# A change to a kernel

A Trainium2 kernel in Tile for eight cores. Each change is traced through the code before it is run; then its result is given, and at the end why.

## The inputs

From the reference program:

~~~python
kernel_name = 'mk_sandwich_d1_jaxref_r4_ffcc90'
~~~

The reference program's inputs, by name, type and shape, before any split over the cores:

~~~text
L0_attn_x: bfloat16 [4, 512, 512]
L0_attn_wq: bfloat16 [2048, 512]
L0_attn_wk: bfloat16 [512, 512]
L0_attn_wv: bfloat16 [512, 512]
L0_attn_wo: bfloat16 [512, 2048]
L0_attn_q_norm_w: bfloat16 [2048]
L0_attn_k_norm_w: bfloat16 [512]
L0_ffn_gate_w: bfloat16 [1408, 512]
L0_ffn_up_w: bfloat16 [1408, 512]
L0_ffn_down_w: bfloat16 [512, 1408]
L0_ffn_gate_s: bfloat16 [1408]
L0_ffn_up_s: bfloat16 [1408]
L0_ffn_down_s: bfloat16 [512]
~~~

## The kernel

This version passes the check below.

~~~python
import numpy as np
import concourse.bass as bass
import concourse.tile as tile
from concourse import mybir
from concourse.masks import make_identity
BF = mybir.dt.bfloat16
F32 = mybir.dt.float32
ALU = mybir.AluOpType
ACT = mybir.ActivationFunctionType
GROUPS = [list(range(8))]
JS = ("core_a", "core_b")
ALL = ("core_a", "core_b", "hbm")
NH = 32
ND = 4
NV = NH - ND
def decay_tables():
    s = np.arange(128)[:, None, None]
    off = np.array([0, 128, 256])[None, :, None]
    slope = (2.0 ** (-0.25 * np.arange(ND, NH)))[None, None, :]
    return np.exp(slope * (s - off - 64.0)).astype(np.float32)
def input_shard_spec():
    return {
        "L0_attn_x": (JS, None, None),
        "L0_attn_wq": (JS, "hbm"),
        "L0_attn_wk": (JS, "hbm"),
        "L0_attn_wv": (JS, "hbm"),
        "L0_attn_wo": ("hbm", JS),
        "L0_ffn_gate_w": (ALL, None),
        "L0_ffn_up_w": (ALL, None),
        "L0_ffn_gate_s": (ALL,),
        "L0_ffn_up_s": (ALL,),
        "L0_ffn_down_w": (ALL, None),
        "L0_ffn_down_s": (ALL,),
    }
def kernel(tc, ins, outs):
    nc = tc.nc
    out = outs[0]
    X = ins["L0_attn_x"]
    par = nc.sync.partition_id() % 2
    with (
        tc.sbuf_pool(name="const", bufs=1) as cp,
        tc.sbuf_pool(name="work", bufs=4) as wp,
        tc.psum_pool(name="ps", bufs=4) as pp,
    ):
        def bank(dtype=F32, cols=512, tag="s"):
            return pp.tile([128, cols], dtype, name="ps" + tag, tag=tag, bufs=4 if tag == "s" else 2)
        ident = cp.tile([128, 128], BF, name="ident")
        make_identity(nc, ident[:])
        ones = cp.tile([128, 128], BF, name="ones")
        nc.vector.memset(ones[:], 1.0)
        mhalf = cp.tile([128, 4], F32, name="mhalf")
        nc.vector.memset(mhalf[:], -0.5)
        half = cp.tile([128, 1], BF, name="half")
        nc.vector.memset(half[:], 0.5)
        wk_n = cp.tile([128, 256], BF, name="wk_n")
        nc.scalar.dma_start(out=wk_n[:], in_=ins["L0_attn_wk"][:, :])
        xs = cp.tile([128, 4, 512], BF, name="xs")
        nc.sync.dma_start(
            out=xs[:, 0:3, :],
            in_=X[0, bass.ds((1 - par) * 128, 384), :].rearrange("(t p) d -> p t d", p=128),
        )
        wq_n = cp.tile([128, 4, 256], BF, name="wq_n")
        wq_v = ins["L0_attn_wq"].rearrange("(h r d) m -> h d r m", h=2, r=4)
        for h in range(2):
            nc.scalar.dma_start(out=wq_n[64 * h:64 * h + 64], in_=wq_v[h])
        nc.sync.dma_start(out=xs[:, 3, :], in_=X[0, bass.ds(par * 128, 128), :])
        wv_n = cp.tile([128, 256], BF, name="wv_n")
        nc.scalar.dma_start(out=wv_n[:], in_=ins["L0_attn_wv"][:, :])
        table = nc.inline_tensor(
            np.stack([np.zeros((128, 1)), np.ones((128, 1))]).astype(np.float32), name="parity"
        )
        flag = cp.tile([128, 1], F32, name="flag")
        nc.sync.dma_start(
            out=flag[:], in_=table[bass.ds(par, 1), :, :].rearrange("a p o -> (a p) o")
        )
        ftab = nc.inline_tensor(decay_tables(), name="decays")
        fac = cp.tile([128, 3, NV], F32, name="fac")
        nc.sync.dma_start(out=fac[:], in_=ftab[:, :, :])
        wo_n = cp.tile([128, 2, 512], BF, name="wo_n")
        nc.scalar.dma_start(
            out=wo_n[:], in_=ins["L0_attn_wo"].rearrange("(t p) c -> p t c", p=128)
        )
        gun, sbc = [], []
        for nm in ("gate", "up"):
            w = ins[f"L0_ffn_{nm}_w"]
            t = cp.tile([128, 2, 512], BF, name=f"{nm}n")
            nc.sync.dma_start(out=t[:, 0], in_=w[0:128, :])
            nc.sync.dma_start(out=t[0:48, 1], in_=w[128:176, :])
            c = cp.tile([128, 176], BF, name=f"{nm}c")
            nc.sync.dma_start(out=c[:], in_=ins[f"L0_ffn_{nm}_s"].rearrange("(o p) -> o p", o=1).to_broadcast([128, 176]))
            gun.append(t)
            sbc.append(c)
        dn = cp.tile([64, 1408], BF, name="dn")
        nc.sync.dma_start(out=dn[:], in_=ins["L0_ffn_down_w"][:, :])
        dc = cp.tile([128, 64], BF, name="dc")
        nc.sync.dma_start(out=dc[:], in_=ins["L0_ffn_down_s"].rearrange("(o p) -> o p", o=1).to_broadcast([128, 64]))
        qn = cp.tile([32, 2, 64], BF, name="qn")
        kn = cp.tile([8, 2, 64], BF, name="kn")
        for i in range(2):
            nc.scalar.dma_start(
                out=qn[:, i, :], in_=ins["L0_attn_q_norm_w"].rearrange("(h d) -> h d", d=64)
            )
            nc.scalar.dma_start(
                out=kn[:, i, :], in_=ins["L0_attn_k_norm_w"].rearrange("(h d) -> h d", d=64)
            )
        sk = cp.tile([128, 256], BF, name="sk")
        sq = cp.tile([128, 1024], BF, name="sq")
        sv = cp.tile([128, 256], BF, name="sv")
        so = cp.tile([128, 1024], BF, name="so")
        sgu = cp.tile([128, 8, 176], BF, name="sgu")
        sd = cp.tile([128, 704], BF, name="sd")
        gk = cp.tile([128, 8, 256], BF, name="gk", tag="gk")
        gq = cp.tile([128, 8, 1024], BF, name="gq", tag="gq")
        gv = cp.tile([128, 8, 256], BF, name="gv", tag="gv")
        go = cp.tile([128, 8, 1024], BF, name="go")
        ggu = cp.tile([128, 8, 8, 176], BF, name="ggu")
        gd = cp.tile([128, 8, 704], BF, name="gd")
        pt = bank(BF, 1024)
        for k in range(2):
            nc.tensor.transpose(pt[:, 128 * k:128 * k + 128], wk_n[:, 128 * k:128 * k + 128], ident[:])
        nc.vector.tensor_copy(sk[:], pt[:, 0:256])
        pt = bank(BF, 1024)
        for k in range(2):
            for r in range(4):
                o = (4 * k + r) * 128
                nc.tensor.transpose(pt[:, o:o + 128], wq_n[:, r, 128 * k:128 * k + 128], ident[:])
        nc.vector.tensor_copy(sq[:, 0:512], pt[:, 0:512])
        nc.scalar.copy(sq[:, 512:1024], pt[:, 512:1024])
        pt = bank(BF, 1024)
        for k in range(2):
            nc.tensor.transpose(pt[:, 128 * k:128 * k + 128], wv_n[:, 128 * k:128 * k + 128], ident[:])
        nc.scalar.copy(sv[:], pt[:, 0:256])
        pt = bank(BF, 1024)
        for r in range(4):
            for t in range(2):
                o = (2 * r + t) * 128
                nc.tensor.transpose(pt[:, o:o + 128], wo_n[:, t, 128 * r:128 * r + 128], ident[:])
        nc.scalar.copy(so[:], pt[:])
        for i in range(2):
            pt = bank(BF, 1024)
            for lo, n in ((0, 128), (128, 48)):
                for k in range(4):
                    nc.tensor.transpose(
                        pt[:, k * 176 + lo:k * 176 + lo + n],
                        gun[i][0:n, lo // 128, 128 * k:128 * k + 128], ident[0:n, 0:n])
            pv = pt[:, 0:704].rearrange("p (k f) -> p k f", k=4)
            sb = sbc[i][:].unsqueeze(1).to_broadcast([128, 4, 176])
            if i == 0:
                nc.vector.tensor_tensor(sgu[:, 0:4, :], pv, sb, op=ALU.mult)
            else:
                nc.vector.scalar_tensor_tensor(sgu[:, 4:8, :], pv, 0.5, sb, op0=ALU.mult, op1=ALU.mult)
        pt = bank(BF, 1024)
        for m in range(11):
            nc.tensor.transpose(
                pt[:, 64 * m:64 * m + 64], dn[:, 128 * m:128 * m + 128], ident[0:64, 0:64]
            )
        nc.vector.tensor_tensor(
            sd[:].rearrange("p (m f) -> p m f", m=11), pt[:, 0:704].rearrange("p (m f) -> p m f", m=11),
            dc[:].unsqueeze(1).to_broadcast([128, 11, 64]), op=ALU.mult)
        pieces = [(gk, sk), (gq, sq), (gv, sv), (go, so), (ggu, sgu), (gd, sd)]
        with tc.collective(
            replica_groups=GROUPS, shared_outs=[g[:] for g, _ in pieces], sems=len(pieces)
        ) as cc:
            for (g, s), sem in zip(pieces, cc.sems):
                if g is ggu:
                    cc.remote_dma_broadcast_einops(g[:], s[:], remote_sem=sem, repeat="R p k f -> S p k R f")
                else:
                    cc.remote_dma_broadcast_einops(g[:], s[:], remote_sem=sem, repeat="R p f -> S p R f")
            for (g, s), sem in zip(pieces, cc.sems):
                cc.wait_inc(sem, 16, acquire=[g[:]])
        dist = cp.tile([128, 3, 128], F32, name="dist")
        nc.gpsimd.iota(dist[:], [[128, 3], [1, 128]], base=0, channel_multiplier=-1,
                       allow_small_or_imprecise_dtypes=True)
        nc.gpsimd.affine_select(out=dist[:], in_=dist[:], pattern=[[128, 3], [1, 128]], base=0,
                                channel_multiplier=-1, compare_op=ALU.is_ge, fill=1.0e6)
        nc.gpsimd.affine_select(out=dist[:], in_=dist[:], pattern=[[-128, 3], [-1, 128]], base=256,
                                channel_multiplier=1, compare_op=ALU.is_ge, fill=1.0e6)
        dec = cp.tile([128, 4, ND, 128], BF, name="dec")
        for h in range(ND):
            nc.scalar.activation(dec[:, 0:3, h, :], dist[:], ACT.Exp, scale=-(2.0 ** (-0.25 * h)))
        frep = cp.tile([128, 4, NV, 65], BF, name="frep", tag="frep")
        for u in range(3):
            nc.scalar.copy(frep[:, u], fac[:, u, :].unsqueeze(2).to_broadcast([128, NV, 65]))
        nc.vector.tensor_scalar(dec[:, 3], dec[:, 1], flag[:], None, op0=ALU.mult)
        nc.vector.tensor_scalar(frep[:, 3], frep[:, 1], flag[:], None, op0=ALU.mult)
        wcol = cp.tile([128, 4, 4], F32, name="wcol")
        pt = bank(BF, 1024)
        nc.tensor.transpose(pt[:, 0:32], qn[:].rearrange("h i d -> h (i d)"), ident[0:32, 0:32])
        nc.tensor.transpose(pt[:, 32:40], kn[:].rearrange("h i d -> h (i d)"), ident[0:8, 0:8])
        knt = cp.tile([128, 8], F32, name="knt")
        nc.vector.tensor_scalar(knt[:], pt[:, 32:40], 0.125, None, op0=ALU.mult)
        for h in range(2):
            sl = slice(64 * h, 64 * h + 64)
            qv = pt[sl, 0:32].rearrange("p (j h r) -> p j h r", j=4, h=2)[:, :, h, :]
            kv = knt[sl].rearrange("p (j h) -> p j h", h=2)[:, :, h:h + 1].to_broadcast([64, 4, 4])
            nc.vector.tensor_tensor(wcol[sl], qv, kv, op=ALU.mult)
        def stats(src, n, nm, eps):
            st = cp.tile([128, n, 6], F32, name=f"st{nm}")
            mv = cp.tile([128, n, 2], F32, name=f"mv{nm}")
            rs = cp.tile([128, n], F32, name=f"rs{nm}")
            for i in range(n):
                nc.vector.bn_stats(st[:, i, :], src[i])
                nc.vector.bn_aggr(mv[:, i, :], st[:, i, :])
            nc.vector.tensor_scalar(rs[:], mv[:, :, 1], eps, None, op0=ALU.add)
            nc.gpsimd.tensor_tensor(rs[:], rs[:], mhalf[:, 0:n], op=ALU.pow)
            return mv, rs
        st1 = cp.tile([128, 4, 6], F32, name="st1")
        mv1 = cp.tile([128, 4, 2], F32, name="mv1")
        nm1 = cp.tile([128, 4], F32, name="nm1")
        hT = cp.tile([128, 4, 512], BF, name="hT")
        for i in range(4):
            nc.vector.bn_stats(st1[:, i, :], xs[:, i, :])
            nc.vector.bn_aggr(mv1[:, i, :], st1[:, i, :])
            hn = wp.tile([128, 512], BF, name="hn", bufs=3)
            if i < 3:
                nc.vector.tensor_scalar(nm1[:, i:i + 1], mv1[:, i, 0:1], -1.0, None, op0=ALU.mult)
                nc.scalar.activation(hn[:], xs[:, i, :], ACT.Identity, bias=nm1[:, i:i + 1])
            else:
                nc.vector.tensor_scalar(hn[:], xs[:, i, :], mv1[:, i, 0:1], None, op0=ALU.subtract)
            pt = bank(BF, 1024)
            for k in range(4):
                nc.tensor.transpose(pt[:, 128 * k:128 * k + 128], hn[:, 128 * k:128 * k + 128], ident[:])
            nc.vector.tensor_copy(
                hT[:, :, 128 * i:128 * i + 128], pt[:, 0:512].rearrange("p (k t) -> p k t", k=4)
            )
        rs1 = cp.tile([128, 4], F32, name="rs1")
        ev1 = cp.tile([128, 4], F32, name="ev1")
        nc.vector.tensor_scalar(rs1[:], mv1[:, :, 1], 1e-5, None, op0=ALU.add)
        nc.vector.tensor_scalar(ev1[:], rs1[:], 1e-6, None, op0=ALU.mult)
        nc.gpsimd.tensor_tensor(rs1[:], rs1[:], mhalf[:], op=ALU.pow)
        blk = cp.tile([128, 2], BF, name="blk")
        nc.vector.memset(blk[:], 0.0)
        for h in range(2):
            nc.vector.memset(blk[64 * h:64 * h + 64, h:h + 1], 1.0)
        kT = cp.tile([128, 4, 512], BF, name="kT")
        ksq = cp.tile([128, 4, 512], BF, name="ksq", tag="C")
        for j in range(4):
            ps = bank()
            for kt in range(4):
                nc.tensor.matmul(
                    ps[:], lhsT=gk[:, 2 * j + kt // 2, 128 * (kt % 2):128 * (kt % 2) + 128],
                    rhs=hT[:, kt, :], start=kt == 0, stop=kt == 3)
            nc.scalar.activation(ksq[:, j, :], ps[:], ACT.Square)
            nc.vector.tensor_copy(kT[:, j, :], ps[:])
        hk = bank(tag="O")
        for t in range(4):
            for j in range(4):
                c = (t * 4 + j) * 2
                nc.tensor.matmul(hk[:, c:c + 2], lhsT=ksq[:, j, 128 * t:128 * t + 128],
                                 rhs=blk[:], start=True, stop=True)
        rk = cp.tile([128, 4], F32, name="rk")
        nc.vector.reduce_sum(rk[:], hk[:, 0:32].rearrange("p (t c) -> p t c", t=4),
                             axis=mybir.AxisListType.X)
        nc.vector.scalar_tensor_tensor(rk[:], rk[:], 1.0 / 512, ev1[:], op0=ALU.mult, op1=ALU.add)
        nc.gpsimd.tensor_tensor(rk[:], rk[:], mhalf[:], op=ALU.pow)
        qT = [[None] * 4 for _ in range(2)]
        def make_q(qt):
            qsq = cp.tile([128, 4, 512], BF, name=f"qsq{qt}", tag="A")
            qw = cp.tile([128, 4, 512], BF, name=f"qw{qt}", tag="B")
            hs = bank(tag="O")
            for j in range(4):
                ps = bank(tag="f")
                for r in range(4):
                    for kt in range(4):
                        o = ((kt % 2) * 4 + r) * 128
                        nc.tensor.matmul(
                            ps[:, 128 * r:128 * r + 128], lhsT=gq[:, 2 * j + kt // 2, o:o + 128],
                            rhs=hT[:, kt, 256 + 128 * qt:384 + 128 * qt], start=kt == 0, stop=kt == 3)
                nc.scalar.activation(qsq[:, j, :], ps[:], ACT.Square)
                nc.vector.tensor_tensor(
                    qw[:, j, :].rearrange("p (r t) -> p r t", r=4), ps[:].rearrange("p (r t) -> p r t", r=4),
                    wcol[:, j, :].unsqueeze(2).to_broadcast([128, 4, 128]), op=ALU.mult)
                for r in range(4):
                    c = (4 * j + r) * 2
                    nc.tensor.matmul(hs[:, c:c + 2], lhsT=qsq[:, j, 128 * r:128 * r + 128],
                                     rhs=blk[:], start=True, stop=True)
            rq = cp.tile([128, 1], F32, name=f"rq{qt}")
            nc.vector.reduce_sum(rq[:], hs[:, 0:32], axis=mybir.AxisListType.X)
            nc.vector.scalar_tensor_tensor(rq[:], rq[:], 1.0 / 2048, ev1[:, 2 + qt:3 + qt],
                                           op0=ALU.mult, op1=ALU.add)
            nc.gpsimd.tensor_tensor(rq[:], rq[:], mhalf[:, 0:1], op=ALU.pow)
            dg = cp.tile([128, 128], BF, name=f"dg{qt}")
            nc.vector.tensor_scalar(dg[:], ident[:], rq[:], None, op0=ALU.mult)
            sp = bank(tag="O")
            nc.tensor.matmul(sp[:, 0:128], lhsT=ones[:], rhs=dg[:], start=True, stop=True)
            rqb = cp.tile([128, 128], BF, name=f"rqb{qt}")
            nc.vector.tensor_copy(rqb[:], sp[:, 0:128])
            for j in range(4):
                t = cp.tile([128, 512], BF, name=f"qT{qt}{j}")
                nc.vector.tensor_tensor(
                    t[:].rearrange("p (r t) -> p r t", r=4),
                    qw[:, j, :].rearrange("p (r t) -> p r t", r=4),
                    rqb[:].unsqueeze(1).to_broadcast([128, 4, 128]), op=ALU.mult)
                qT[qt][j] = t
        V = [cp.tile([128, 8, 65], BF, name=f"V{i}") for i in range(4)]
        for i in range(4):
            nc.gpsimd.memset(V[i][:, :, 64:65], 1.0)
        gv_v = gv[:].rearrange("p (j x) f -> p j x f", x=2)
        def make_v(i):
            ps = bank(tag="f")
            for kt in range(4):
                nc.tensor.matmul(
                    ps[:], lhsT=hT[:, kt, 128 * i:128 * i + 128],
                    rhs=gv_v[:, :, kt // 2, 128 * (kt % 2):128 * (kt % 2) + 128],
                    start=kt == 0, stop=kt == 3)
            nc.scalar.activation(V[i][:, :, 0:64], ps[:].rearrange("p (g d) -> p g d", g=8),
                                 ACT.Copy, scale=rs1[:, i:i + 1])
        def scale_v(slot, u):
            t = cp.tile([128, NV, 65], BF, name=f"vd{slot}{u}")
            n = NV // 4
            nc.vector.tensor_tensor(
                t[:].rearrange("p (g r) d -> p g r d", r=4),
                V[slot][:, ND // 4:8, :].unsqueeze(2).to_broadcast([128, n, 4, 65]),
                frep[:, u].rearrange("p (g r) d -> p g r d", r=4), op=ALU.mult)
            return t
        UNITS = (((0, 2), (1, 1), (2, 0)), ((3, 0), (0, 3)))
        aT_all = cp.tile([128, 2, 16, 128], BF, name="aT")
        a_t = [cp.tile([128, 2048], BF, name=f"a{qt}", tag=("gk", "gv")[qt]) for qt in range(2)]
        aT = [aT_all[:, qt] for qt in range(2)]
        def attention(qt):
            vd = [scale_v(slot, u) for slot, u in UNITS[qt]]
            for j in range(4):
                probs = [[], []]
                for n, (slot, u) in enumerate(UNITS[qt]):
                    es = []
                    for h in range(2):
                        sl = slice(64 * h, 64 * h + 64)
                        ps = bank()
                        nc.tensor.matmul(
                            ps[:], lhsT=kT[sl, j, 128 * slot:128 * slot + 128],
                            rhs=qT[qt][j][sl, :], start=True, stop=True)
                        es.append(ps)
                    for h in range(2):
                        g = 2 * j + h
                        p = wp.tile([128, 512], BF, name="p", bufs=12)
                        nc.scalar.activation(p[:], es[h][:], ACT.Exp, scale=rk[:, slot:slot + 1])
                        if 4 * g < ND:
                            nc.vector.tensor_tensor(
                                p[:], p[:], dec[:, u, 4 * g:4 * g + 4, :].rearrange("p r t -> p (r t)"),
                                op=ALU.mult)
                        elif u in (0, 2):
                            sgn = 1 if u == 0 else -1
                            pv = p[:].rearrange("p (r t) -> p r t", r=4)
                            nc.gpsimd.affine_select(
                                out=pv, in_=pv, pattern=[[0, 4], [sgn, 128]], base=0,
                                channel_multiplier=-sgn, compare_op=ALU.is_ge, fill=0.0)
                        probs[h].append(p)
                for h in range(2):
                    g = 2 * j + h
                    O = bank(tag="O")
                    for r in range(4):
                        for n, (slot, u) in enumerate(UNITS[qt]):
                            head = 4 * g + r
                            rhs = V[slot][:, g, :] if head < ND else vd[n][:, head - ND, :]
                            nc.tensor.matmul(
                                O[:, 65 * r:65 * r + 65], lhsT=probs[h][n][:, 128 * r:128 * r + 128],
                                rhs=rhs, start=n == 0, stop=n == len(UNITS[qt]) - 1)
                    Ov = O[:, 0:260].rearrange("p (r c) -> p r c", c=65)
                    rc = wp.tile([128, 4, 1], F32, name="rc", bufs=3)
                    nc.vector.reciprocal(rc[:], Ov[:, :, 64:65])
                    nc.vector.tensor_tensor(
                        a_t[qt][:, 256 * g:256 * g + 256].rearrange("p (r d) -> p r d", r=4),
                        Ov[:, :, 0:64], rc[:].to_broadcast([128, 4, 64]), op=ALU.mult)
                pt = bank(BF, 1024, tag="f")
                for i in range(4):
                    nc.tensor.transpose(pt[:, 128 * i:128 * i + 128],
                                        a_t[qt][:, 512 * j + 128 * i:512 * j + 128 * i + 128], ident[:])
                nc.vector.tensor_copy(aT[qt][:, 4 * j:4 * j + 4, :],
                                      pt[:, 0:512].rearrange("p (i t) -> p i t", i=4))
        go_v = go[:].rearrange("p s (r f) -> p s r f", r=4)
        ggu_v = ggu[:].rearrange("p k s f -> p k (s f)")
        x1 = cp.tile([128, 2, 512], F32, name="x1", tag="C")
        fin = cp.tile([128, 2, 512], BF, name="fin", tag="T2")
        hd = cp.tile([128, 2, 11, 128], BF, name="hd", tag="frep")
        def mean_rstd(src, nm):
            st = cp.tile([128, 6], F32, name=f"st{nm}")
            mv = cp.tile([128, 2], F32, name=f"mv{nm}")
            rs = cp.tile([128, 1], F32, name=f"rs{nm}")
            nc.vector.bn_stats(st[:], src)
            nc.vector.bn_aggr(mv[:], st[:])
            nc.vector.tensor_scalar(rs[:], mv[:, 1:2], 1e-5, None, op0=ALU.add)
            nc.gpsimd.tensor_tensor(rs[:], rs[:], mhalf[:, 0:1], op=ALU.pow)
            return mv[:, 0:1], rs[:]
        def add_norm(dst, src, add, nm):
            m, rs = mean_rstd(src, nm)
            t = wp.tile([128, 512], F32, name="t", bufs=2)
            nc.vector.tensor_scalar(t[:], src, m, None, op0=ALU.subtract)
            nc.vector.scalar_tensor_tensor(dst, t[:], rs, add, op0=ALU.mult, op1=ALU.add)
        h2T = [cp.tile([128, 4, 128], BF, name=f"h2T{qt}") for qt in range(2)]
        def proj(qt):
            y = bank(tag="f")
            for i in range(16):
                nc.tensor.matmul(y[:], lhsT=aT[qt][:, i, :],
                                 rhs=go_v[:, 2 * (i // 4):2 * (i // 4) + 2, i % 4, :],
                                 start=i == 0, stop=i == 15)
            add_norm(x1[:, qt, :], y[:], xs[:, 2 + qt, :], f"2{qt}")
            m, rs = mean_rstd(x1[:, qt, :], f"3{qt}")
            hn = wp.tile([128, 512], BF, name="hn", bufs=3)
            nc.vector.tensor_scalar(hn[:], x1[:, qt, :], m, None, op0=ALU.subtract)
            dg = cp.tile([128, 128], BF, name=f"dh{qt}")
            nc.vector.tensor_scalar(dg[:], ident[:], rs, None, op0=ALU.mult)
            pt = bank(tag="f")
            for k in range(4):
                nc.tensor.matmul(pt[:, 128 * k:128 * k + 128], lhsT=hn[:, 128 * k:128 * k + 128],
                                 rhs=dg[:], start=True, stop=True)
            nc.vector.tensor_copy(h2T[qt][:], pt[:].rearrange("p (k t) -> p k t", k=4))
        def ffn(qt):
            for m0 in range(0, 11, 2):
                n = min(2, 11 - m0)
                ps = bank(tag="f")
                for gu in range(2):
                    for e in range(n):
                        for k in range(4):
                            o = (2 * gu + e) * 128
                            nc.tensor.matmul(
                                ps[:, o:o + 128],
                                lhsT=ggu_v[:, 4 * gu + k, 128 * (m0 + e):128 * (m0 + e) + 128],
                                rhs=h2T[qt][:, k, :], start=k == 0, stop=k == 3)
                th = wp.tile([128, 256], F32, name="th", bufs=3)
                c = 128 * n
                nc.scalar.activation(th[:, 0:c], ps[:, 0:c], ACT.Tanh, scale=0.5)
                nc.vector.scalar_tensor_tensor(th[:, 0:c], th[:, 0:c], 1.0, ps[:, 0:c],
                                               op0=ALU.add, op1=ALU.mult)
                nc.vector.tensor_tensor(
                    hd[:, qt, m0:m0 + n, :].rearrange("p m t -> p (m t)"), th[:, 0:c],
                    ps[:, 256:256 + c], op=ALU.mult)
            y = bank(tag="f")
            for m in range(11):
                nc.tensor.matmul(y[:], lhsT=hd[:, qt, m, :],
                                 rhs=gd[:, :, 64 * m:64 * m + 64], start=m == 0, stop=m == 10)
            add_norm(fin[:, qt, :], y[:], x1[:, qt, :], f"4{qt}")
        make_q(0)
        for i in range(3):
            make_v(i)
        attention(0)
        make_q(1)
        make_v(3)
        attention(1)
        proj(0)
        proj(1)
        ffn(0)
        ffn(1)
        allo = cp.tile([128, 2, 8, 512], BF, name="allo", tag="gq")
        with tc.collective(replica_groups=GROUPS, shared_outs=[allo[:]], sems=2) as cc:
            for qt in range(2):
                cc.remote_dma_broadcast_einops(
                    allo[:, qt], fin[:, qt, :], remote_sem=cc.sems[qt], repeat="R p f -> S p R f")
            for qt in range(2):
                cc.wait_inc(cc.sems[qt], 16, acquire=[allo[:, qt]])
        al_v = allo[:].rearrange("p q (j x) f -> p q j x f", x=2)
        for qt in range(2):
            for x in range(2):
                row = (3 - x) * 128 if qt == 0 else x * 128
                eng = nc.sync if x == 0 else nc.scalar
                eng.dma_start(out=out[:, row:row + 128, :].rearrange("j p f -> p j f"),
                              in_=al_v[:, qt, :, x, :])
~~~

## The check

Each version is built for the chip and then run in the instruction-level simulator with its race detector on. The run must end, and the outputs must be finite and agree with the reference within bounds. A version can fail by a data race, a semaphore race, a deadlock, NaN or inf, wrong values, a read of memory that it has not written, or a refusal by the build. The simulator fills memory that was never written with NaN and refuses most reads of bytes that still belong to an earlier tile. Tile gives a tile its slot at its first write; tiles of one tag take their slots in the order in which the code first writes them, while other ready work may be reordered; a deadlock over slots is found when the kernel is built.

## Change 1, to the kernel above

~~~diff
--- before.py
+++ after.py
@@ -9,6 +9,7 @@
 ACT = mybir.ActivationFunctionType
 GROUPS = [list(range(8))]
 JS = ("core_a", "core_b")
+ENG = mybir.EngineType
 ALL = ("core_a", "core_b", "hbm")
 NH = 32
 ND = 4
@@ -50,8 +51,8 @@
         nc.vector.memset(ones[:], 1.0)
         mhalf = cp.tile([128, 4], F32, name="mhalf")
         nc.vector.memset(mhalf[:], -0.5)
-        half = cp.tile([128, 1], BF, name="half")
-        nc.vector.memset(half[:], 0.5)
+        warm = cp.tile([128, 1], F32, name="warm")
+        nc.scalar.activation(warm[:], mhalf[:, 0:1], ACT.Exp)
         wk_n = cp.tile([128, 256], BF, name="wk_n")
         nc.scalar.dma_start(out=wk_n[:], in_=ins["L0_attn_wk"][:, :])
         xs = cp.tile([128, 4, 512], BF, name="xs")
@@ -66,6 +67,35 @@
         nc.sync.dma_start(out=xs[:, 3, :], in_=X[0, bass.ds(par * 128, 128), :])
         wv_n = cp.tile([128, 256], BF, name="wv_n")
         nc.scalar.dma_start(out=wv_n[:], in_=ins["L0_attn_wv"][:, :])
+        wo_n = cp.tile([128, 2, 512], BF, name="wo_n")
+        nc.scalar.dma_start(
+            out=wo_n[:], in_=ins["L0_attn_wo"].rearrange("(t p) c -> p t c", p=128)
+        )
+        qn = cp.tile([32, 2, 64], BF, name="qn")
+        kn = cp.tile([8, 2, 64], BF, name="kn")
+        nc.sync.dma_start(
+            out=qn[:], in_=ins["L0_attn_q_norm_w"].rearrange("(h o d) -> h o d", o=1, d=64)
+            .to_broadcast([32, 2, 64]))
+        nc.sync.dma_start(
+            out=kn[:], in_=ins["L0_attn_k_norm_w"].rearrange("(h o d) -> h o d", o=1, d=64)
+            .to_broadcast([8, 2, 64]))
+        gun, sbc = [], []
+        for nm in ("gate", "up"):
+            t = cp.tile([88, 2, 512], BF, name=f"{nm}n")
+            nc.sync.dma_start(out=t[:], in_=ins[f"L0_ffn_{nm}_w"].rearrange("(t p) d -> p t d", t=2))
+            c = cp.tile([128, 176], BF, name=f"{nm}c")
+            nc.sync.dma_start(
+                out=c[:], in_=ins[f"L0_ffn_{nm}_s"].rearrange("(o p) -> o p", o=1).to_broadcast([128, 176]))
+            gun.append(t)
+            sbc.append(c)
+        dn = cp.tile([64, 1408], BF, name="dn")
+        nc.sync.dma_start(out=dn[:], in_=ins["L0_ffn_down_w"][:, :])
+        dc = cp.tile([128, 64], BF, name="dc")
+        nc.sync.dma_start(
+            out=dc[:], in_=ins["L0_ffn_down_s"].rearrange("(o p) -> o p", o=1).to_broadcast([128, 64]))
+        ftab = nc.inline_tensor(decay_tables(), name="decays")
+        fac = cp.tile([128, 3, NV], F32, name="fac")
+        nc.sync.dma_start(out=fac[:], in_=ftab[:, :, :])
         table = nc.inline_tensor(
             np.stack([np.zeros((128, 1)), np.ones((128, 1))]).astype(np.float32), name="parity"
         )
@@ -73,36 +103,6 @@
         nc.sync.dma_start(
             out=flag[:], in_=table[bass.ds(par, 1), :, :].rearrange("a p o -> (a p) o")
         )
-        ftab = nc.inline_tensor(decay_tables(), name="decays")
-        fac = cp.tile([128, 3, NV], F32, name="fac")
-        nc.sync.dma_start(out=fac[:], in_=ftab[:, :, :])
-        wo_n = cp.tile([128, 2, 512], BF, name="wo_n")
-        nc.scalar.dma_start(
-            out=wo_n[:], in_=ins["L0_attn_wo"].rearrange("(t p) c -> p t c", p=128)
-        )
-        gun, sbc = [], []
-        for nm in ("gate", "up"):
-            w = ins[f"L0_ffn_{nm}_w"]
-            t = cp.tile([128, 2, 512], BF, name=f"{nm}n")
-            nc.sync.dma_start(out=t[:, 0], in_=w[0:128, :])
-            nc.sync.dma_start(out=t[0:48, 1], in_=w[128:176, :])
-            c = cp.tile([128, 176], BF, name=f"{nm}c")
-            nc.sync.dma_start(out=c[:], in_=ins[f"L0_ffn_{nm}_s"].rearrange("(o p) -> o p", o=1).to_broadcast([128, 176]))
-            gun.append(t)
-            sbc.append(c)
-        dn = cp.tile([64, 1408], BF, name="dn")
-        nc.sync.dma_start(out=dn[:], in_=ins["L0_ffn_down_w"][:, :])
-        dc = cp.tile([128, 64], BF, name="dc")
-        nc.sync.dma_start(out=dc[:], in_=ins["L0_ffn_down_s"].rearrange("(o p) -> o p", o=1).to_broadcast([128, 64]))
-        qn = cp.tile([32, 2, 64], BF, name="qn")
-        kn = cp.tile([8, 2, 64], BF, name="kn")
-        for i in range(2):
-            nc.scalar.dma_start(
-                out=qn[:, i, :], in_=ins["L0_attn_q_norm_w"].rearrange("(h d) -> h d", d=64)
-            )
-            nc.scalar.dma_start(
-                out=kn[:, i, :], in_=ins["L0_attn_k_norm_w"].rearrange("(h d) -> h d", d=64)
-            )
         sk = cp.tile([128, 256], BF, name="sk")
         sq = cp.tile([128, 1024], BF, name="sq")
         sv = cp.tile([128, 256], BF, name="sv")
@@ -115,74 +115,110 @@
         go = cp.tile([128, 8, 1024], BF, name="go")
         ggu = cp.tile([128, 8, 8, 176], BF, name="ggu")
         gd = cp.tile([128, 8, 704], BF, name="gd")
-        pt = bank(BF, 1024)
-        for k in range(2):
-            nc.tensor.transpose(pt[:, 128 * k:128 * k + 128], wk_n[:, 128 * k:128 * k + 128], ident[:])
-        nc.vector.tensor_copy(sk[:], pt[:, 0:256])
-        pt = bank(BF, 1024)
-        for k in range(2):
-            for r in range(4):
-                o = (4 * k + r) * 128
-                nc.tensor.transpose(pt[:, o:o + 128], wq_n[:, r, 128 * k:128 * k + 128], ident[:])
-        nc.vector.tensor_copy(sq[:, 0:512], pt[:, 0:512])
-        nc.scalar.copy(sq[:, 512:1024], pt[:, 512:1024])
-        pt = bank(BF, 1024)
-        for k in range(2):
-            nc.tensor.transpose(pt[:, 128 * k:128 * k + 128], wv_n[:, 128 * k:128 * k + 128], ident[:])
-        nc.scalar.copy(sv[:], pt[:, 0:256])
-        pt = bank(BF, 1024)
-        for r in range(4):
+        st1 = cp.tile([128, 4, 6], F32, name="st1")
+        mv1 = cp.tile([128, 4, 2], F32, name="mv1")
+        nm1 = cp.tile([128, 4], F32, name="nm1")
+        hT = cp.tile([128, 4, 512], BF, name="hT")
+        rs1 = cp.tile([128, 4], F32, name="rs1")
+        ev1 = cp.tile([128, 4], F32, name="ev1")
+        kT = cp.tile([128, 4, 512], BF, name="kT")
+        ksq = cp.tile([128, 4, 512], BF, name="ksq", tag="C")
+        blk = cp.tile([128, 2], BF, name="blk")
+        nc.vector.memset(blk[:], 0.0)
+        for h in range(2):
+            nc.vector.memset(blk[64 * h:64 * h + 64, h:h + 1], 1.0)
+        rk = cp.tile([128, 4], F32, name="rk")
+        pieces = [(gk, sk), (gq, sq), (gv, sv), (go, so), (ggu, sgu), (gd, sd)]
+        with (
+            tc.collective(
+                replica_groups=GROUPS, shared_outs=[g[:] for g, _ in pieces], sems=len(pieces)
+            ) as cc,
+            tc.manual_schedule(engines={ENG.PE, ENG.DVE, ENG.Activation}),
+        ):
+            def gather(n):
+                g, src = pieces[n]
+                cc.remote_dma_broadcast_einops(
+                    g[:], src[:], remote_sem=cc.sems[n],
+                    repeat="R p k f -> S p k R f" if g is ggu else "R p f -> S p R f")
+                cc.wait_inc(cc.sems[n], 16, acquire=[g[:]])
+            def transposes(blocks):
+                pt = bank(BF, 1024)
+                for o, src in blocks:
+                    p, n = src.shape[0], src.shape[1]
+                    nc.tensor.transpose(pt[0:n, o:o + p], src, ident[0:p, 0:p])
+                return pt
+            pt = transposes([(128 * k, wk_n[:, 128 * k:128 * k + 128]) for k in range(2)])
+            nc.vector.tensor_copy(sk[:], pt[:, 0:256])
+            gather(0)
+            for k in range(2):
+                pt = transposes([(128 * r, wq_n[:, r, 128 * k:128 * k + 128]) for r in range(4)])
+                if k == 0:
+                    nc.vector.tensor_copy(sq[:, 0:512], pt[:, 0:512])
+                else:
+                    nc.scalar.copy(sq[:, 512:1024], pt[:, 0:512])
+            gather(1)
+            pt = transposes([(128 * k, wv_n[:, 128 * k:128 * k + 128]) for k in range(2)])
+            nc.scalar.copy(sv[:], pt[:, 0:256])
+            gather(2)
+            hn = []
+            for i in range(4):
+                hn.append(wp.tile([128, 512], BF, name="hn", bufs=4))
+            def flip(i):
+                pt = transposes([(128 * k, hn[i][:, 128 * k:128 * k + 128]) for k in range(4)])
+                copy = nc.vector.tensor_copy if i > 1 else nc.scalar.copy
+                copy(hT[:, :, 128 * i:128 * i + 128], pt[:, 0:512].rearrange("p (k t) -> p k t", k=4))
+            for i in range(4):
+                nc.vector.bn_stats(st1[:, i, :], xs[:, i, :])
+                nc.vector.bn_aggr(mv1[:, i, :], st1[:, i, :])
+                if i < 3:
+                    nc.vector.tensor_scalar(nm1[:, i:i + 1], mv1[:, i, 0:1], -1.0, None, op0=ALU.mult)
+                    nc.scalar.activation(hn[i][:], xs[:, i, :], ACT.Identity, bias=nm1[:, i:i + 1])
+                else:
+                    nc.vector.tensor_scalar(hn[i][:], xs[:, i, :], mv1[:, i, 0:1], None, op0=ALU.subtract)
+            for i in range(4):
+                flip(i)
+            nc.vector.tensor_scalar(rs1[:], mv1[:, :, 1], 1e-5, None, op0=ALU.add)
+            nc.vector.tensor_scalar(ev1[:], rs1[:], 1e-6, None, op0=ALU.mult)
+            nc.gpsimd.tensor_tensor(rs1[:], rs1[:], mhalf[:], op=ALU.pow)
             for t in range(2):
-                o = (2 * r + t) * 128
-                nc.tensor.transpose(pt[:, o:o + 128], wo_n[:, t, 128 * r:128 * r + 128], ident[:])
-        nc.scalar.copy(so[:], pt[:])
-        for i in range(2):
-            pt = bank(BF, 1024)
-            for lo, n in ((0, 128), (128, 48)):
-                for k in range(4):
-                    nc.tensor.transpose(
-                        pt[:, k * 176 + lo:k * 176 + lo + n],
-                        gun[i][0:n, lo // 128, 128 * k:128 * k + 128], ident[0:n, 0:n])
-            pv = pt[:, 0:704].rearrange("p (k f) -> p k f", k=4)
-            sb = sbc[i][:].unsqueeze(1).to_broadcast([128, 4, 176])
-            if i == 0:
-                nc.vector.tensor_tensor(sgu[:, 0:4, :], pv, sb, op=ALU.mult)
-            else:
-                nc.vector.scalar_tensor_tensor(sgu[:, 4:8, :], pv, 0.5, sb, op0=ALU.mult, op1=ALU.mult)
-        pt = bank(BF, 1024)
-        for m in range(11):
-            nc.tensor.transpose(
-                pt[:, 64 * m:64 * m + 64], dn[:, 128 * m:128 * m + 128], ident[0:64, 0:64]
-            )
-        nc.vector.tensor_tensor(
-            sd[:].rearrange("p (m f) -> p m f", m=11), pt[:, 0:704].rearrange("p (m f) -> p m f", m=11),
-            dc[:].unsqueeze(1).to_broadcast([128, 11, 64]), op=ALU.mult)
-        pieces = [(gk, sk), (gq, sq), (gv, sv), (go, so), (ggu, sgu), (gd, sd)]
-        with tc.collective(
-            replica_groups=GROUPS, shared_outs=[g[:] for g, _ in pieces], sems=len(pieces)
-        ) as cc:
-            for (g, s), sem in zip(pieces, cc.sems):
-                if g is ggu:
-                    cc.remote_dma_broadcast_einops(g[:], s[:], remote_sem=sem, repeat="R p k f -> S p k R f")
+                pt = transposes([(256 * r + 128 * t, wo_n[:, t, 128 * r:128 * r + 128]) for r in range(4)])
+                nc.scalar.copy(
+                    so[:].rearrange("p (r t f) -> p r t f", r=4, t=2)[:, :, t, :],
+                    pt[:, 0:1024].rearrange("p (r t f) -> p r t f", r=4, t=2)[:, :, t, :])
+            gather(3)
+            for j in range(4):
+                ps = bank()
+                for kt in range(4):
+                    nc.tensor.matmul(
+                        ps[:], lhsT=gk[:, 2 * j + kt // 2, 128 * (kt % 2):128 * (kt % 2) + 128],
+                        rhs=hT[:, kt, :], start=kt == 0, stop=kt == 3)
+                nc.scalar.activation(ksq[:, j, :], ps[:], ACT.Square)
+                nc.vector.tensor_copy(kT[:, j, :], ps[:])
+            for i in range(2):
+                pt = transposes([(k * 176 + 88 * t, gun[i][:, t, 128 * k:128 * k + 128])
+                                 for t in range(2) for k in range(4)])
+                pv = pt[:, 0:704].rearrange("p (k f) -> p k f", k=4)
+                sb = sbc[i][:].unsqueeze(1).to_broadcast([128, 4, 176])
+                if i == 0:
+                    nc.vector.tensor_tensor(sgu[:, 0:4, :], pv, sb, op=ALU.mult)
                 else:
-                    cc.remote_dma_broadcast_einops(g[:], s[:], remote_sem=sem, repeat="R p f -> S p R f")
-            for (g, s), sem in zip(pieces, cc.sems):
-                cc.wait_inc(sem, 16, acquire=[g[:]])
-        dist = cp.tile([128, 3, 128], F32, name="dist")
-        nc.gpsimd.iota(dist[:], [[128, 3], [1, 128]], base=0, channel_multiplier=-1,
-                       allow_small_or_imprecise_dtypes=True)
-        nc.gpsimd.affine_select(out=dist[:], in_=dist[:], pattern=[[128, 3], [1, 128]], base=0,
-                                channel_multiplier=-1, compare_op=ALU.is_ge, fill=1.0e6)
-        nc.gpsimd.affine_select(out=dist[:], in_=dist[:], pattern=[[-128, 3], [-1, 128]], base=256,
-                                channel_multiplier=1, compare_op=ALU.is_ge, fill=1.0e6)
-        dec = cp.tile([128, 4, ND, 128], BF, name="dec")
-        for h in range(ND):
-            nc.scalar.activation(dec[:, 0:3, h, :], dist[:], ACT.Exp, scale=-(2.0 ** (-0.25 * h)))
-        frep = cp.tile([128, 4, NV, 65], BF, name="frep", tag="frep")
-        for u in range(3):
-            nc.scalar.copy(frep[:, u], fac[:, u, :].unsqueeze(2).to_broadcast([128, NV, 65]))
-        nc.vector.tensor_scalar(dec[:, 3], dec[:, 1], flag[:], None, op0=ALU.mult)
-        nc.vector.tensor_scalar(frep[:, 3], frep[:, 1], flag[:], None, op0=ALU.mult)
+                    nc.vector.scalar_tensor_tensor(sgu[:, 4:8, :], pv, 0.5, sb, op0=ALU.mult, op1=ALU.mult)
+            gather(4)
+            pt = transposes([(64 * m, dn[:, 128 * m:128 * m + 128]) for m in range(11)])
+            nc.vector.tensor_tensor(
+                sd[:].rearrange("p (m f) -> p m f", m=11), pt[:, 0:704].rearrange("p (m f) -> p m f", m=11),
+                dc[:].unsqueeze(1).to_broadcast([128, 11, 64]), op=ALU.mult)
+            gather(5)
+        hk = bank(tag="f")
+        for t in range(4):
+            for j in range(4):
+                c = (t * 4 + j) * 2
+                nc.tensor.matmul(hk[:, c:c + 2], lhsT=ksq[:, j, 128 * t:128 * t + 128],
+                                 rhs=blk[:], start=True, stop=True)
+        nc.vector.reduce_sum(rk[:], hk[:, 0:32].rearrange("p (t c) -> p t c", t=4),
+                             axis=mybir.AxisListType.X)
+        nc.vector.scalar_tensor_tensor(rk[:], rk[:], 1.0 / 512, ev1[:], op0=ALU.mult, op1=ALU.add)
+        nc.gpsimd.tensor_tensor(rk[:], rk[:], mhalf[:], op=ALU.pow)
         wcol = cp.tile([128, 4, 4], F32, name="wcol")
         pt = bank(BF, 1024)
         nc.tensor.transpose(pt[:, 0:32], qn[:].rearrange("h i d -> h (i d)"), ident[0:32, 0:32])
@@ -194,70 +230,10 @@
             qv = pt[sl, 0:32].rearrange("p (j h r) -> p j h r", j=4, h=2)[:, :, h, :]
             kv = knt[sl].rearrange("p (j h) -> p j h", h=2)[:, :, h:h + 1].to_broadcast([64, 4, 4])
             nc.vector.tensor_tensor(wcol[sl], qv, kv, op=ALU.mult)
-        def stats(src, n, nm, eps):
-            st = cp.tile([128, n, 6], F32, name=f"st{nm}")
-            mv = cp.tile([128, n, 2], F32, name=f"mv{nm}")
-            rs = cp.tile([128, n], F32, name=f"rs{nm}")
-            for i in range(n):
-                nc.vector.bn_stats(st[:, i, :], src[i])
-                nc.vector.bn_aggr(mv[:, i, :], st[:, i, :])
-            nc.vector.tensor_scalar(rs[:], mv[:, :, 1], eps, None, op0=ALU.add)
-            nc.gpsimd.tensor_tensor(rs[:], rs[:], mhalf[:, 0:n], op=ALU.pow)
-            return mv, rs
-        st1 = cp.tile([128, 4, 6], F32, name="st1")
-        mv1 = cp.tile([128, 4, 2], F32, name="mv1")
-        nm1 = cp.tile([128, 4], F32, name="nm1")
-        hT = cp.tile([128, 4, 512], BF, name="hT")
-        for i in range(4):
-            nc.vector.bn_stats(st1[:, i, :], xs[:, i, :])
-            nc.vector.bn_aggr(mv1[:, i, :], st1[:, i, :])
-            hn = wp.tile([128, 512], BF, name="hn", bufs=3)
-            if i < 3:
-                nc.vector.tensor_scalar(nm1[:, i:i + 1], mv1[:, i, 0:1], -1.0, None, op0=ALU.mult)
-                nc.scalar.activation(hn[:], xs[:, i, :], ACT.Identity, bias=nm1[:, i:i + 1])
-            else:
-                nc.vector.tensor_scalar(hn[:], xs[:, i, :], mv1[:, i, 0:1], None, op0=ALU.subtract)
-            pt = bank(BF, 1024)
-            for k in range(4):
-                nc.tensor.transpose(pt[:, 128 * k:128 * k + 128], hn[:, 128 * k:128 * k + 128], ident[:])
-            nc.vector.tensor_copy(
-                hT[:, :, 128 * i:128 * i + 128], pt[:, 0:512].rearrange("p (k t) -> p k t", k=4)
-            )
-        rs1 = cp.tile([128, 4], F32, name="rs1")
-        ev1 = cp.tile([128, 4], F32, name="ev1")
-        nc.vector.tensor_scalar(rs1[:], mv1[:, :, 1], 1e-5, None, op0=ALU.add)
-        nc.vector.tensor_scalar(ev1[:], rs1[:], 1e-6, None, op0=ALU.mult)
-        nc.gpsimd.tensor_tensor(rs1[:], rs1[:], mhalf[:], op=ALU.pow)
-        blk = cp.tile([128, 2], BF, name="blk")
-        nc.vector.memset(blk[:], 0.0)
-        for h in range(2):
-            nc.vector.memset(blk[64 * h:64 * h + 64, h:h + 1], 1.0)
-        kT = cp.tile([128, 4, 512], BF, name="kT")
-        ksq = cp.tile([128, 4, 512], BF, name="ksq", tag="C")
-        for j in range(4):
-            ps = bank()
-            for kt in range(4):
-                nc.tensor.matmul(
-                    ps[:], lhsT=gk[:, 2 * j + kt // 2, 128 * (kt % 2):128 * (kt % 2) + 128],
-                    rhs=hT[:, kt, :], start=kt == 0, stop=kt == 3)
-            nc.scalar.activation(ksq[:, j, :], ps[:], ACT.Square)
-            nc.vector.tensor_copy(kT[:, j, :], ps[:])
-        hk = bank(tag="O")
-        for t in range(4):
-            for j in range(4):
-                c = (t * 4 + j) * 2
-                nc.tensor.matmul(hk[:, c:c + 2], lhsT=ksq[:, j, 128 * t:128 * t + 128],
-                                 rhs=blk[:], start=True, stop=True)
-        rk = cp.tile([128, 4], F32, name="rk")
-        nc.vector.reduce_sum(rk[:], hk[:, 0:32].rearrange("p (t c) -> p t c", t=4),
-                             axis=mybir.AxisListType.X)
-        nc.vector.scalar_tensor_tensor(rk[:], rk[:], 1.0 / 512, ev1[:], op0=ALU.mult, op1=ALU.add)
-        nc.gpsimd.tensor_tensor(rk[:], rk[:], mhalf[:], op=ALU.pow)
         qT = [[None] * 4 for _ in range(2)]
         def make_q(qt):
             qsq = cp.tile([128, 4, 512], BF, name=f"qsq{qt}", tag="A")
             qw = cp.tile([128, 4, 512], BF, name=f"qw{qt}", tag="B")
-            hs = bank(tag="O")
             for j in range(4):
                 ps = bank(tag="f")
                 for r in range(4):
@@ -270,6 +246,8 @@
                 nc.vector.tensor_tensor(
                     qw[:, j, :].rearrange("p (r t) -> p r t", r=4), ps[:].rearrange("p (r t) -> p r t", r=4),
                     wcol[:, j, :].unsqueeze(2).to_broadcast([128, 4, 128]), op=ALU.mult)
+            hs = bank(tag="f")
+            for j in range(4):
                 for r in range(4):
                     c = (4 * j + r) * 2
                     nc.tensor.matmul(hs[:, c:c + 2], lhsT=qsq[:, j, 128 * r:128 * r + 128],
@@ -281,7 +259,7 @@
             nc.gpsimd.tensor_tensor(rq[:], rq[:], mhalf[:, 0:1], op=ALU.pow)
             dg = cp.tile([128, 128], BF, name=f"dg{qt}")
             nc.vector.tensor_scalar(dg[:], ident[:], rq[:], None, op0=ALU.mult)
-            sp = bank(tag="O")
+            sp = bank(tag="f")
             nc.tensor.matmul(sp[:, 0:128], lhsT=ones[:], rhs=dg[:], start=True, stop=True)
             rqb = cp.tile([128, 128], BF, name=f"rqb{qt}")
             nc.vector.tensor_copy(rqb[:], sp[:, 0:128])
@@ -388,18 +366,18 @@
             nc.vector.scalar_tensor_tensor(dst, t[:], rs, add, op0=ALU.mult, op1=ALU.add)
         h2T = [cp.tile([128, 4, 128], BF, name=f"h2T{qt}") for qt in range(2)]
         def proj(qt):
-            y = bank(tag="f")
+            y = bank(tag="f" if qt == 0 else "s")
             for i in range(16):
                 nc.tensor.matmul(y[:], lhsT=aT[qt][:, i, :],
                                  rhs=go_v[:, 2 * (i // 4):2 * (i // 4) + 2, i % 4, :],
                                  start=i == 0, stop=i == 15)
             add_norm(x1[:, qt, :], y[:], xs[:, 2 + qt, :], f"2{qt}")
             m, rs = mean_rstd(x1[:, qt, :], f"3{qt}")
-            hn = wp.tile([128, 512], BF, name="hn", bufs=3)
+            hn = wp.tile([128, 512], BF, name="hn", bufs=4)
             nc.vector.tensor_scalar(hn[:], x1[:, qt, :], m, None, op0=ALU.subtract)
             dg = cp.tile([128, 128], BF, name=f"dh{qt}")
             nc.vector.tensor_scalar(dg[:], ident[:], rs, None, op0=ALU.mult)
-            pt = bank(tag="f")
+            pt = bank()
             for k in range(4):
                 nc.tensor.matmul(pt[:, 128 * k:128 * k + 128], lhsT=hn[:, 128 * k:128 * k + 128],
                                  rhs=dg[:], start=True, stop=True)
@@ -407,7 +385,7 @@
         def ffn(qt):
             for m0 in range(0, 11, 2):
                 n = min(2, 11 - m0)
-                ps = bank(tag="f")
+                ps = bank()
                 for gu in range(2):
                     for e in range(n):
                         for k in range(4):
@@ -424,17 +402,34 @@
                 nc.vector.tensor_tensor(
                     hd[:, qt, m0:m0 + n, :].rearrange("p m t -> p (m t)"), th[:, 0:c],
                     ps[:, 256:256 + c], op=ALU.mult)
-            y = bank(tag="f")
+            y = bank(tag="O")
             for m in range(11):
                 nc.tensor.matmul(y[:], lhsT=hd[:, qt, m, :],
                                  rhs=gd[:, :, 64 * m:64 * m + 64], start=m == 0, stop=m == 10)
             add_norm(fin[:, qt, :], y[:], x1[:, qt, :], f"4{qt}")
+        dist = cp.tile([128, 3, 128], F32, name="dist")
+        nc.gpsimd.iota(dist[:], [[128, 3], [1, 128]], base=0, channel_multiplier=-1,
+                       allow_small_or_imprecise_dtypes=True)
+        nc.gpsimd.affine_select(out=dist[:], in_=dist[:], pattern=[[128, 3], [1, 128]], base=0,
+                                channel_multiplier=-1, compare_op=ALU.is_ge, fill=1.0e6)
+        nc.gpsimd.affine_select(out=dist[:], in_=dist[:], pattern=[[-128, 3], [-1, 128]], base=256,
+                                channel_multiplier=1, compare_op=ALU.is_ge, fill=1.0e6)
+        dec = cp.tile([128, 4, ND, 128], BF, name="dec")
+        frep = cp.tile([128, 4, NV, 65], BF, name="frep", tag="frep")
         make_q(0)
+        for u in (2, 1, 0):
+            for q in range(4):
+                sl = slice(7 * q, 7 * q + 7)
+                nc.gpsimd.tensor_copy(frep[:, u, sl], fac[:, u, sl].unsqueeze(2).to_broadcast([128, 7, 65]))
+        for h in range(ND):
+            nc.scalar.activation(dec[:, 0:3, h, :], dist[:], ACT.Exp, scale=-(2.0 ** (-0.25 * h)))
         for i in range(3):
             make_v(i)
         attention(0)
         make_q(1)
         make_v(3)
+        nc.vector.tensor_scalar(dec[:, 3], dec[:, 1], flag[:], None, op0=ALU.mult)
+        nc.vector.tensor_scalar(frep[:, 3], frep[:, 1], flag[:], None, op0=ALU.mult)
         attention(1)
         proj(0)
         proj(1)
~~~

### Trace

1. Hunks in order.
 - `ENG` names the engine types.
 - `half` goes; `warm` [128,1] F32 gets an Exp.
 - Loads are reordered; `qn`, `kn` become broadcast DMAs; gate and up become [88,2,512] with a single DMA each.
 - The transposes, layer norm, K projection and gathers move into one collective under `tc.manual_schedule(engines={ENG.PE, ENG.DVE, ENG.Activation})`. `hn` is a list of four, bufs 4.
 - `hk`, `hs`, `sp` move from tag "O" to "f", and the `hs` matmuls to a second loop.
 - `proj` and `ffn` take "s" and "O" banks.
 - `dist`, `dec`, `frep` move after `make_q(0)`; slab 3 moves before `attention(1)`.

2. Removed names. Is `half` or `stats` used anywhere later? `half` has only its memset, and nothing calls `stats`, so both were dead. `warm` reads `mhalf[:, 0:1]`, filled by the memset above it, and nobody reads `warm`.

3. Gate and up layout. The view `"(t p) d -> p t d", t=2` of 176 rows gives p=88, and row f = 88t+p. The block offset is `k * 176 + 88 * t`: k=0,t=0 covers 0..87; k=1,t=1 covers 264..351; k=3,t=1 covers 616..703. Column k*176+f therefore holds row f, the layout the old 128+48 split gave. In `transposes`, src is [88,128], so p=88, n=128, output `pt[0:128, o:o+88]`, identity `ident[0:88, 0:88]`. The Trainium skill's PSUM page says a 2-byte transpose writes pairs as one 4-byte word; 88 is even and every offset is even, so each element lands at its place. All 704 columns that the product reads are written.

4. Other blocks. `wq`: for each k a fresh bank holds r=0..3 in 0..511; k=0 goes to `sq[:, 0:512]`, k=1 to `sq[:, 512:1024]`, matching (4k+r)*128. `wo`: for t=0 columns 256r..256r+127 are written, for t=1 256r+128..256r+255; each copy picks `[:, :, t, :]`, so the unwritten half of each bank is not read. `dn`: 11 blocks of 64, the last at 640..703. `qn` is a repeated DMA source, [32,2,64] on both sides, and the DMA page allows a repeating source.

5. Does the fixed order on PE, DVE and ACT close a cycle through the four "s" slots? First writes in order: wk, wq0, wq1, wv, flip0..3, wo0, wo1, K0..3, gate, up, down. PE for flip0 needs wk's slot, freed by the DVE copy into `sk`, which is DVE's first read there. ACT's list is sq(k=1), sv, hn0..2, flip0, flip1, so0, so1, Square0..3. DVE's is sk, sq(k=0), stats, hn3, flip2, flip3, rs1, ev1, kT0..3, gate, up, down. ACT's hn0 needs `nm1` column 0 from DVE, which by then waits on nothing but `xs`. flip0 on PE needs hn0 and sits after the wv transposes. K0 needs wk's third successor in that slot, flip or wo banks, whose readers stand earlier in both lists. Every wait points backwards in program order, so the program order itself is a valid run.

6. Can a gather starve? K0 on PE waits for `gk`, filled by `gather(0)`, whose source `sk` needs only the first PE and DVE work on each core. Gathers 4 and 5 are sent after K, and no earlier step waits for them. If `wait_inc(n)` blocks the queue that issues send n+1, every core still reaches send n first with no need of send n+1. Each `cc.sems[n]` has one send per core and one wait for 16, so no increment of another piece can meet it. `rs1`'s pow on GpSimd needs `mv1` only and feeds nothing before `make_v`.

7. hn tiles. Four slots, four live tiles, first writes 0,1,2 on ACT and 3 on DVE. The tile() calls all precede the writes, but slots follow writes, and four slots hold all four. `proj` asks with bufs=4 as well, after the flips read them.

8. The two tiles of tag "frep": `hd` is now called before `frep`. Does `hd` take the single slot first? The slot is given at first write: `frep` is written after `make_q(0)`, `hd` only in `ffn(0)`. `frep`'s last readers are the `scale_v` calls of `attention(1)`, before `ffn(0)`, so the slot changes hands in order.

9. Slab contents. Units of `attention(0)` use u = 2,1,0; all three are written by the GpSimd copies, q=0 covering 0..6 and q=3 covering 21..27, all 28 heads, from SBUF to SBUF. `dec[:, 0:3]` is written for h=0..3. Units of `attention(1)` use u=0 and 3; slab 3 of both is written just before from slab 1 and `flag`. The closures find `dec` and `frep` bound before their first call.

10. PSUM tags. s 4, O 2, f 2 is eight banks, unchanged. `make_q`: f carries ps0..3, hs, sp; each is evacuated before the second next one is needed, and `qsq` keeps all four j until the `hs` loop. Each `hs` pair of columns is a lone start/stop matmul, so clearing bits hurts nothing. In `proj(1)` y and pt both sit in "s"; y is evacuated by `add_norm`. `ffn` y in "O" follows attention's O tiles, already read. No tile holds a bank while waiting for one later in its tag.

11. SBUF space: the `hn` slot adds 1024 bytes. Summed with 32-byte padding: constants and weights 18432, send tiles 9344, gather tiles 74752, `dist`/`dec`/`frep` 20192, `wcol`/`knt` 96, norm and K tiles with tag C 12576, A and B 8192, rq/dg/rqb 1088, qT 8192, V 4224, vd 5*3648=18240, aT 8192, T2 2048, mean_rstd 576, h2T 2048, dh 512. That makes 188704. The work pool: hn 4096, p 12288, rc 96, t 4096, th 3072, 23648. Total 212352. The Trainium skill's SBUF page puts 224-16, about 208 KiB, as usable; about 500 bytes remain. The fit is narrow but it holds by this sum.

12. Shared reading of K's bank by ACT Square and DVE copy: both lines name the same `ps`, and Tile serializes same-bank pairs of two engines; the manual schedule fixes an order and the printed lines remove no semaphore. What `manual_schedule` does inside the builder is not printed.

13. Weighing. No fault came out of the layout, slots, gathers or slabs. The riskiest new access is PE's read of `gk` inside the collective, closed by `cc.wait_inc(cc.sems[n], 16, acquire=[g[:]])` issued in `gather(0)`; next is the margin of about 500 bytes. The forecast is a pass, with the residual doubt on a space refusal or a cycle in the fixed schedule.

Verdict before the run: it passes the check (chance of passing: 82 in 100).

### Result

The version passed the check.

## Why change 1 passed

A near version failed with a data race:

~~~text
concourse.bass_interp.WorkerRaceCondition: Worker process crashed during simulation: 1 (exit code 1), 3 (exit code 1), 4 (exit code 1), 5 (exit code 1), 6 (exit code 1), 7 (exit code 1), 8 (exit code 1)
Worker 1 raised bass_rust.RaceCondition: Multi-core race on gk_154: prior op issued by core 0, current op issued by core 0 (detected on core 0)
READ(gk_154) without proper synchronization with prior op WRITE(gk_154) that updates collective_0_88 to 6, but this READ only waited on collective_0_88 >= 0.
[cut]
~~~

From that version to this one:

~~~diff
--- before.py
+++ after.py
@@ -141,4 +141,5 @@
                     g[:], src[:], remote_sem=cc.sems[n],
                     repeat="R p k f -> S p k R f" if g is ggu else "R p f -> S p R f")
+                cc.wait_inc(cc.sems[n], 16, acquire=[g[:]])
             def transposes(blocks):
                 pt = bank(BF, 1024)
@@ -209,6 +210,4 @@
                 dc[:].unsqueeze(1).to_broadcast([128, 11, 64]), op=ALU.mult)
             gather(5)
-            for n, (g, _) in enumerate(pieces):
-                cc.wait_inc(cc.sems[n], 16, acquire=[g[:]])
         hk = bank(tag="f")
         for t in range(4):
~~~

The most breakable place is the K projection, now traced inside the collective: `lhsT=gk[:, 2 * j + kt // 2, ...]` reads `gk`, which all eight cores push into, 2 counts each, 16 in all. A settled tool fact decides the case: `cc.wait_inc`, as called here, executes nothing and makes this core's later accesses to the buffers in `acquire=` wait for the count, not its earlier ones. The declaration must therefore be traced before the read. Here `gather(0)` sends and then runs `cc.wait_inc(cc.sems[n], 16, acquire=[g[:]])`, well ahead of the four K matmul groups, so they wait for 16.

The near version lacked that line in `gather` and declared all six waits in a loop after `gather(5)`. The K matmuls were already traced by then. Its message fits: READ(gk_154) "only waited on collective_0_88 >= 0" against a WRITE that brings the semaphore to 6. The message names no instruction for the read; it is the K matmul, the only line in the kernel that reads `gk`.

Because the declaration holds no engine, placing it between sends does not delay gathers 1 to 3. The original kernel was safe differently: it read `gk` only after the collective's block had declared every wait.

On a chip. No chip run of this version is shown, and a pass in the simulator leaves that open.

The trace in hindsight. The forecast was right. Step 13, resting on step 6, decided it: it named PE's read of `gk` and the closing `wait_inc` line. Step 5 is false in "K0 needs wk's third successor in that slot": among the "s" tiles K0 is the eleventh; were the four slots used in rotation it would follow wq1 and flip2, and wk's third successor would be K2; the conclusion survives. Step 6 is false in "needs `mv1` only": the pow reads `rs1` and `mhalf`, and overwrites `rs1` after `ev1` reads it. Step 1 is false in "`proj` and `ffn` take "s" and "O" banks": y of `proj(0)` stays in "f". Step 1 is also false in "`dist`, `dec`, `frep` move after `make_q(0)`": the three tile() calls and the GpSimd lines that fill `dist` stand before `make_q(0)`, and only the fills of `dec` and `frep` come after it. Step 11 recounts to 212352 with about 500 left. Step 6 left open whether `wait_inc` blocks; the tool facts say it does not. The pass settles the builder doubts: space and the fixed schedule.

To carry over. When a read of a gathered buffer moves inside its collective, check that the `cc.wait_inc` acquiring that buffer is traced before the read, since it orders only later accesses.
